# A change to a kernel

A Trainium2 kernel in raw Bass. Each change is traced through the code before it is run; then its result is given, and at the end why.

## The inputs

The reference program's inputs, by name, type and shape:

~~~text
L0_attn_a_X: float32 [8, 256, 128]
L0_attn_a_Wq: float32 [128, 256]
L0_attn_a_Wk: float32 [128, 256]
L0_attn_a_Wv: float32 [128, 256]
L0_attn_a_Wo: float32 [256, 128]
L0_attn_a_lambda_q1: float32 [16, 8]
L0_attn_a_lambda_k1: float32 [16, 8]
L0_attn_a_lambda_q2: float32 [16, 8]
L0_attn_a_lambda_k2: float32 [16, 8]
L0_attn_a_rms_scale: float32 [16]
L0_attn_b_Wq: float32 [128, 128]
L0_attn_b_Wk: float32 [128, 128]
L0_attn_b_Wv: float32 [128, 128]
L0_attn_b_Wo: float32 [128, 128]
L0_ffn_fc1_A: float32 [32, 128, 64]
L0_ffn_fc1_B: float32 [32, 64, 512]
L0_ffn_fc2_A: float32 [32, 512, 64]
L0_ffn_fc2_B: float32 [32, 64, 128]
L0_ffn_fc1_logits: float32 [32]
L0_ffn_fc2_logits: float32 [32]
~~~

## The kernel

This version passes the check below. Parts that the changes do not touch are left out, as marked.

~~~python
from contextlib import ExitStack
import numpy as np
import concourse.bass as bass
from concourse import mybir
F32 = mybir.dt.float32
BF16 = mybir.dt.bfloat16
I32 = mybir.dt.int32
ALU = mybir.AluOpType
ACT = mybir.ActivationFunctionType
AX = mybir.AxisListType.X
P = 128
SEQS, SEQ, D = 8, 256, 128
TILES = SEQS * SEQ // P
FIRST = 1
TPS = SEQ // P
HEADS, DH = 16, 8
DV = 2 * DH
ROOT_OF_INV_DV = 0.25
MAPS = 2 * HEADS
F = 512
FCH = F // P
PRIMS, R = 32, 64
KR = PRIMS * R // P
# ... lines 24 to 39 left out
HMAPS = GMAPS // 2
GROUPS = SEQS * MAPS // GMAPS
UMAPS = 4
UNITS = SEQS * MAPS // UMAPS
UPG = GMAPS // UMAPS
UPS = MAPS // UMAPS
SLOTS = 16
BANKS_U = 3
PROBS = 4
PARTS = 3
L_SHIFT, L_EXP, L_PV, L_OT, L_VAUG = 4, 6, 8, 9, 5
L_DEN, L_DIFF, L_SQ, L_MS, L_ROOT, L_NORM, L_OPT, L_OPROJ, L_STAT = 16, 17, 19, 19, 20, 21, 22, 23, 23
def live(index, count):
    return not isinstance(index, int) or 0 <= index < count
def past(value):
    return not isinstance(value, int) or value > 0
def hybrid_kernel(nc, X, Wq, Wk, Wv, Wo, lq1, lk1, lq2, lk2, rms_scale, bWq, bWk, bWv, bWo,
# ... lines 57 to 59 left out
    parts_dram = nc.dram_tensor("qk_parts", (SEQS, 2, COMPS + 1, P, SEQ), BF16, kind="Internal").ap()
    with ExitStack() as ctx:
# ... lines 62 to 65 left out
        ps = ctx.enter_context(nc.psum_tensor("ps", [P, 8, 512], F32))
        xs = sb("xs", [P, TILES, D])
        moments = sb("moments", [P, TILES, 2])
# ... lines 69 to 71 left out
        rstd = sb("rstd", [P, TILES])
# ... lines 73 to 75 left out
        ident = sb("ident", [P, P])
# ... lines 77 to 92 left out
        lam = sb("lam", [P, HEADS])
# ... lines 94 to 100 left out
        w1 = sb("w1", [P, F])
# ... lines 102 to 105 left out
        qk_parts = sb("qk_parts_sb", [P, PARTS, 2, COMPS, SEQ], BF16)
        qk_rest = sb("qk_rest", [P, 2, 2, 512])
        a1T = sb("a1T", [P, KR, P])
# ... lines 109 to 111 left out
        def carve(at, shape, dt=F32, parts=P):
            n = int(np.prod(shape))
            words = n if dt == F32 else n // 2
            ap = arena[0:parts, at:at + words]
            if dt != F32:
                ap = ap.bitcast(dt)
            names = "abcdef"[:len(shape)]
            if len(shape) > 1:
                ap = ap.rearrange(f"p ({' '.join(names)}) -> p {' '.join(names)}",
                                  **{k: s for k, s in zip(names[1:], shape[1:])})
            return ap, at + words
        a1, at = carve(0, (PRIMS * R,))
        b1, at = carve(at, (KR, F))
        a2, at = carve(at, (FCH, PRIMS, R))
        b2, at = carve(at, (KR, D))
        vaug, at = carve(0, (2, TPS, HEADS, DV + 1))
        rowmax, at = carve(at, (2, TPS, GMAPS))
        shift, at = carve(at, (2, SHIFT_ROWS, SEQ), BF16, GMAPS)
        probs, at = carve(at, (PROBS, BANKS_U, 512))
        ot_sb, at = carve(at, (2, SEQ))
        o_sb, at = carve(at, (2, TPS, MAPS, DV + 1))
        rden, at = carve(at, (TPS, MAPS))
        rden2, at = carve(at, (TPS, HEADS))
        o1, at = carve(at, (TPS, HEADS, DV))
        o2, at = carve(at, (TPS, HEADS, DV))
        o_n, at = carve(at, (TPS, HEADS, DV))
# ... lines 138 to 143 stand in the diff
            return ap.rearrange("p (h t) -> p h t", h=2)
        def stack_rows(slot, side, half, n):
            return stacks[TILE_ROWS * half:TILE_ROWS * half + n, slot, side]
        junk_columns = iter(range(16))
        def load_log_exp(act):
            nc.scalar.preload_act_table_set("natural_log_exp_and_others")
        def load_table(act, function):
            column = next(junk_columns)
            nc.scalar.activation(junk[:, column:column + 1], eps[:], function)
# ... lines 153 to 181 left out
        parts_out = [sem(f"parts_out{i}") for i in range(PARTS)]
# ... lines 183 to 195 left out
        acc_done = sem("acc_done")
        w12_done = sem("w12_done")
        def load_stack(eng, g, slot):
            half = slot % 2
            seq = g // 2
            row = GMAPS * SEQ
            whole = parts_dram[seq, half]
            for w, (q_at, k_at) in enumerate(WINDOWS):
                for h in range(2):
                    src = bass.AP(whole.tensor, whole.offset + q_at * P * SEQ + h * HMAPS * SEQ,
# ... lines 206 to 226 left out
        FGROUPS = 4 + KR
        X_BANK, PROJ_BANKS, ACC_BANK, FT_BANK = 0, (1, 2, 3, 7), 4, 5
        FACTORS = (((0, 1), ()), ((2,), (0,)), ((3,), (1,)), ((), (2,)), ((), (3,)), ((4, 5), ()),
# ... lines 230 to 264 left out
        def factors_tensor(pe, slot):
            def factor_transposes(i):
# ... lines 267 to 272 left out
                for j in range(4):
                    if i < 4:
                        c = 4 * i + j
                        src = a1[:, c * P:(c + 1) * P]
                    else:
                        src = a2[:, j, 2 * (i - 4):2 * (i - 3)].rearrange("p k r -> p (k r)")
# ... lines 279 to 298 left out
            ahead, behind = FACTORS[slot]
# ... lines 300 to 429 left out
        def project_vector(dve):
# ... lines 431 to 499 left out
            for b in range(SEQS):
# ... lines 501 to 511 left out
                if b == 4:
                    dve.wait_ge(acc_done, 4)
                    nc.vector.tensor_copy(w1[:], ps[:, ACC_BANK, :]).then_inc(w12_done, 1)
# ... lines 515 to 563 left out
        scoredT = sem("scoredT")
        exp_done = sem("exp_done")
        masked = sem("masked")
        pv_done = sem("pv_done")
        ot_copied = sem("ot_copied")
        ott_done = sem("ott_done")
        o_copied = sem("o_copied")
        rden_done = sem("rden_done")
        post = sem("post")
        sq_done = sem("sq_done")
        ms_raw = sem("ms_raw")
        ms_log = sem("ms_log")
        normed = sem("normed")
        nT_done = sem("nT_done")
        oT_done = sem("oT_done")
        oproj_done = sem("oproj_done")
        resid_done = sem("resid_done")
        st2_done = sem("st2_done")
# ... lines 582 to 588 stand in the diff
                for j in range(SLOTS):
                    emit(it, j)
                    if it == 0 and j <= HEAD_SLOTS:
                        head(j)
            for j in range(L_STAT - UPS + 1):
                amid(j)
# ... lines 595 to 600 stand in the diff
            return (SLOTS // UPS) * it + (j - lag) // UPS
        def shifts_before(it, j):
            return (SLOTS // UPG) * it + (j - L_SHIFT - 1) // UPG + 1
        def attend_sync(sp):
            sp.wait_ge(parts_out[1], 48)
# ... lines 606 to 616 left out
            for b in range(SEQS - PARTS, SEQS):
                sp.wait_ge(parts_out[b % PARTS], 48 * (b // PARTS + 1))
            for it in range(GROUPS // 4 - 1):
                for k in range(4):
                    g = 4 * it + k
                    store_shift(g + 1, (k + 1) % 4)
                    sp.wait_ge(scoredT, BANKS_U * UPG * (g + 1))
                    load_stack(sp, g + 4, k)
            for g in range(GROUPS - 4, GROUPS - 1):
                store_shift(g + 1, (g + 1) % 4)
# ... lines 627 to 633 stand in the diff
                        mrms.unsqueeze(2).to_broadcast([P, TPS * HEADS, DV]),
                        op=ALU.mult).then_inc(normed, 1)
            for started in (post, normed):
                pool.sem_inc(started, FIRST)
            def emit(it, j):
                n = unit(it, j, L_EXP)
                if live(n, UNITS):
                    r = (j - L_EXP) % PROBS
                    for s in range(BANKS_U):
                        pool.wait_ge(exp_done, BANKS_U * n + s + 1)
# ... lines 644 to 646 left out
                        else:
                            diag = probs[:, r, s, :].rearrange("p (m q) -> p m q", m=UMAPS)
                        nc.gpsimd.affine_select(out=diag, in_=diag, compare_op=ALU.is_ge, fill=0.0, base=0,
                                                pattern=[[0, 2 if s < 2 else UMAPS], [1, P]],
                                                channel_multiplier=-1).then_inc(masked, 1)
                        if s == 1:
                            normalise(it, j)
# ... lines 654 to 660 stand in the diff
                    pool.wait_ge(rden_done, b + 1)
                    if past(b):
                        pool.wait_ge(post, FIRST + 4 * b)
                        pool.wait_ge(normed, FIRST + b)
                    nc.gpsimd.tensor_tensor(rden2, rden.rearrange("p t (h c) -> p t h c", c=2)[:, :, :, 1],
                                            lam[:].unsqueeze(1).to_broadcast([P, TPS, HEADS]),
                                            op=ALU.mult).then_inc(post, 1)
                    nc.gpsimd.tensor_tensor(o1.rearrange("p t h d -> p (t h) d"), num[:, :, 0, 0:DV],
# ... lines 669 to 675 stand in the diff
                    nc.gpsimd.tensor_tensor(
                        o2.rearrange("p t h d -> p (t h) d"), num[:, :, 1, 0:DV],
                        rden2.rearrange("p t h -> p (t h)").unsqueeze(2).to_broadcast([P, TPS * HEADS, DV]),
                        op=ALU.mult).then_inc(post, 1)
                    pool.wait_ge(post, FIRST + 4 * b + 3)
                    nc.gpsimd.tensor_tensor(o1, o1, o2, op=ALU.subtract).then_inc(post, 1)
            turns(pool, emit, amid, lambda slot: None)
        def attend_scalar(act, amid):
            def emit(it, j):
                n = unit(it, j, L_EXP)
                g = group(it, j, L_SHIFT)
                if live(n, UNITS):
                    r = (j - L_EXP) % PROBS
                    if past(n - PROBS + 1):
                        act.wait_ge(pv_done, n - PROBS + 1)
                    for s in range(BANKS_U):
                        act.wait_ge(scoredT, BANKS_U * n + s + 1)
# ... lines 693 to 699 left out
                            inverse_root(it, j)
                if not live(n, UNITS) and (j - L_SHIFT) % UPG == 0 and live(g, GROUPS):
                    shift_high(it, j)
                if not live(n, UNITS):
# ... lines 704 to 717 stand in the diff
                    if u == 0 and past(b - 1):
                        act.wait_ge(post, FIRST + 4 * (b - 1))
                    src = ps[:, M_BANK, 0:TPS * P].rearrange("p (t m d) -> p t m d", t=TPS, m=UMAPS)
                    nc.scalar.copy(o_sb[:, v, :, UMAPS * u:UMAPS * u + UMAPS, :],
                                   src[:, :, :, 0:DV + 1]).then_inc(o_copied, 1)
                columns(it, j)
                b = seq(it, j, L_VAUG)
                if (j - L_VAUG) % UPS == 0 and live(b, SEQS):
                    if past(b - 1):
                        act.wait_ge(pv_done, UPS * (b - 1))
                    nc.scalar.copy(vaug[:, (j - L_VAUG) // UPS % 2].rearrange("p t h d -> p t (h d)"),
                                   values[:, bass.ds(TPS * b, TPS), :, :].rearrange("p t h d -> p t (h d)"))\
# ... lines 730 to 736 stand in the diff
                    nc.scalar.activation(o_n.rearrange("p t h d -> p (t h d)"),
                                         o1.rearrange("p t h d -> p (t h d)"), ACT.Square,
                                         scale=ROOT_OF_INV_DV).then_inc(sq_done, 1)
            def inverse_root(it, j):
                b = seq(it, j, L_ROOT)
                if (j - L_ROOT) % UPS == 0 and live(b, SEQS):
                    act.wait_ge(ms_raw, FIRST + b + 1)
                    nc.scalar.activation(msum, msum, ACT.Ln, bias=eps[:, 0:1]).then_inc(ms_log, 1)
                    act.wait_ge(ms_log, b + 1)
                    if past(b):
                        act.wait_ge(normed, FIRST + b)
# ... lines 748 to 754 stand in the diff
            def shift_high(it, j):
                g, k = group(it, j, L_SHIFT), (j - L_SHIFT) // UPG
                act.wait_ge(maxT_done, g + 1)
                if past(g - 1):
                    for h in range(2):
                        act.wait_ge(shift_in[(k - 2) % 4][h], 32 * (it + (k - 2) // 4 + 1))
                nc.scalar.activation(shift[:, k % 2, 0, :], ps[0:GMAPS, M_BANK, 0:SEQ], ACT.Copy,
                                     scale=-1.0).then_inc(shift_hi, 1)
            def head(slot):
                if slot < HEAD_SLOTS:
                    scale_factors_scalar(act, SEQS + slot)
                if slot == HEAD_SLOTS - 1:
                    act.wait_ge(acc_done, FGROUPS)
                    nc.scalar.copy(w2[:].rearrange("p a b -> p (a b)"), ps[:, ACC_BANK, :]).then_inc(w12_done, 1)
            turns(act, emit, amid, head)
        def attend_vector(dve, amid):
            for started in (ms_raw, resid_done, mom2_done, root):
                dve.sem_inc(started, FIRST)
            def shift_low(it, j):
                g = group(it, j, L_SHIFT)
                if (j - L_SHIFT) % UPG == 0 and live(g, GROUPS):
                    k = (j - L_SHIFT) // UPG
                    dve.wait_ge(shift_hi, g + 1)
                    nc.vector.scalar_tensor_tensor(
                        out=shift[:, k % 2, 1, :], in0=ps[0:GMAPS, M_BANK, 0:SEQ], scalar=-1.0,
                        in1=shift[:, k % 2, 0, :], op0=ALU.mult, op1=ALU.subtract).then_inc(shift_lo, 1)
            def residual(it, j):
                b = seq(it, j, L_OPROJ)
                if (j - L_OPROJ) % UPS == 0 and live(b, SEQS):
                    dve.wait_ge(oproj_done, b + 1)
                    x2 = xs[:, bass.ds(2 * b, 2), :].rearrange("p t d -> p (t d)")
                    nc.vector.tensor_tensor(x2, ps[:, M_BANK, 0:TPS * D], x2, op=ALU.add)\
                        .then_inc(resid_done, 1)
            def mean_squares(it, j):
                b = seq(it, j, L_MS)
                if (j - L_MS) % UPS == 0 and live(b, SEQS):
                    dve.wait_ge(sq_done, b + 1)
                    if past(b):
# ... lines 793 to 798 stand in the diff
                    uu, gs = j % UPG, j // UPG % 2
                    dve.wait_ge(scored, BANKS_U * n + 1)
                    carry_wait(dve, tick_dve)
                    for m in range(UMAPS):
                        block = ps[:, S_BANK, m * P:(m + 1) * P]
                        at = UMAPS * uu + m
# ... lines 805 to 810 left out
                    dve.wait_ge(scored, BANKS_U * (n + 1))
                    nc.vector.tensor_reduce(
                        out=rowmax[:, gs, 1, UMAPS * uu:UMAPS * (uu + 1)],
                        in_=ps[:, S_BANK + 1:S_BANK + 3, :].rearrange("p b (m k) -> p (b m) k", m=2),
                        axis=AX, op=ALU.max).then_inc(maxed, 2)
# ... lines 816 to 822 stand in the diff
                    v = (j - L_DEN) // UPS % 2
                    dve.wait_ge(o_copied, UPS * (b + 1))
# ... lines 825 to 830 stand in the diff
                    token_moments(dve, tick_dve, TPS * b, TPS, st2_done, mom2_done, b, FIRST)
            def head(slot):
                if slot < HEAD_SLOTS:
                    scale_factors_vector(dve, SEQS + slot)
                if slot == HEAD_SLOTS:
                    scaled_wait(dve, FGROUPS - 1)
                    nc.vector.memset(ps[:, O_BANK:O_BANK + 2, 0:SEQ], 0.0).then_inc(cleared, 1)
            turns(dve, emit, amid, head)
        def attend_tensor(pe, amid):
            pe.sem_inc(nT_done, FIRST)
            def scores_wait(it, j, s):
                n = unit(it, j, 0)
                slot = j // UPG % 4
                if live(n, UNITS):
                    if s == 0 and j % UPG == 0:
                        pe.wait_ge(stack_in[slot], 16 * 2 * len(WINDOWS) * (it + 1))
                    if past(n):
                        pe.wait_ge(maxed, BANKS_U * (n - 1) + s + 1)
# ... lines 849 to 870 left out
            def shifted_wait(it, j, s):
                n = unit(it, j, L_EXP)
                jj = j - L_EXP
                if live(n, UNITS):
                    if s == 0 and jj % 2 == 0:
                        pe.wait_ge(shift_in[jj // UPG % 4][jj % UPG // 2], 32 * (it + jj // SLOTS + 1))
                    if past(BANKS_U * n + s - 1):
                        pe.wait_ge(exp_done, BANKS_U * n + s - 1)
                    if n == 0 and s == 1:
                        pe.wait_ge(w12_done, 2)
            def shifted(it, j, s, m):
# ... lines 882 to 887 left out
                if s < 2:
                    last = nc.tensor.matmul(bank[:, m * SEQ:(m + 1) * SEQ], k[:, m0 + 2 * s + m, 0:P],
                                            q[:, m0 + 2 * s + m, :], start=True, stop=True)
                    if m == 1:
                        last.then_inc(scoredT, 1)
                else:
                    last = nc.tensor.matmul(bank[:, m * P:(m + 1) * P], k[:, m0 + m, P:SEQ],
                                            q[:, m0 + m, P:SEQ], start=True, stop=True)
                    if m == UMAPS - 1:
                        last.then_inc(scoredT, 1)
# ... lines 898 to 911 left out
            def weigh_values(it, j, t):
# ... lines 913 to 933 left out
                if t == 1:
                    last.then_inc(pv_done, 1)
            def emit(it, j):
# ... lines 937 to 941 left out
                if (j - L_SHIFT) % UPG == 0 and live(g, GROUPS):
                    k = (j - L_SHIFT) // UPG
                    pe.wait_ge(maxed, BANKS_U * UPG * (g + 1))
# ... lines 945 to 956 left out
                if live(n, UNITS):
# ... lines 958 to 960 left out
                    if (j - L_OPT - 1) % UPS == 0 and live(b, SEQS):
                        pe.wait_ge(oT_done, b + 1)
                    b = seq(it, j, L_OPROJ)
                    if (j - L_OPROJ) % UPS == 0 and live(b, SEQS):
                        pe.wait_ge(resid_done, FIRST + b + 1)
                    pe.wait_ge(ot_copied, n + 1)
                    if past(n):
                        pe.wait_ge(o_copied, n)
# ... lines 969 to 971 left out
                    last.then_inc(ott_done, 1)
                b = seq(it, j, L_OPT)
                if (j - L_OPT) % UPS == 0 and live(b, SEQS):
                    pe.wait_ge(normed, FIRST + b + 1)
                    transposes_copied(it, j + 1)
                    if past(b):
                        pe.wait_ge(resid_done, FIRST + b)
# ... lines 979 to 983 left out
                    last.then_inc(nT_done, 1)
            def transposes_copied(it, j):
                n = unit(it, j, L_OT)
                n = min(n, UNITS) if isinstance(n, int) else n
                if past(n):
                    pe.wait_ge(o_copied, n)
            def output_projection(it, j):
                b = seq(it, j, L_OPROJ)
                if (j - L_OPROJ) % UPS == 0 and live(b, SEQS):
                    pe.wait_ge(oT_done, b + 1)
                    transposes_copied(it, j)
                    for t in range(TPS):
                        for c in range(2):
                            last = nc.tensor.matmul(ps[:, M_BANK, t * D:(t + 1) * D], oT[:, t, c, :],
                                                    wo[:, c, :], start=(c == 0), stop=(c == 1))
                    last.then_inc(oproj_done, 1)
            def head(slot):
                if slot < HEAD_SLOTS:
                    factors_tensor(pe, SEQS + slot)
            turns(pe, emit, amid, head)
# ... lines 1004 to 1017 stand in the diff
                nc.scalar.activation(log_var[:, c], moments[:, c, 1], ACT.Ln, bias=eps[:, 0:1]).then_inc(S["log"], 1)
        def block_rstd(act, S, *blocks):
            for k in blocks:
                c = slice(BT * k, BT * k + BT)
                act.wait_ge(S["log"], k + 1)
                nc.scalar.activation(rstd[:, c], log_var[:, c], ACT.Exp, scale=-0.5).then_inc(S["rstd"], 1)
        def block_shift(dve, S, *blocks):
            for k in blocks:
                c = slice(BT * k, BT * k + BT)
                dve.wait_ge(S["rstd"], k + 1)
                nc.vector.scalar_tensor_tensor(out=shift_ln[:, c], in0=moments[:, c, 0], scalar=-1.0,
                                               in1=rstd[:, c], op0=ALU.mult, op1=ALU.mult).then_inc(S["ln"], 1)
# ... lines 1030 to 1032 left out
        def feed_rows_scalar(act, S, k):
            act.wait_ge(S["ln"], k + 1)
            if k >= 2:
                act.wait_ge(S["xT"], k - 1)
            for t in range(BT):
                last = normed_rows(act, f_xn[:, k % 2, t, :], BT * k + t)
            last.then_inc(S["xn"], 1)
        def feed_columns_scalar(act, S, k):
# ... lines 1041 to 1074 stand in the diff
            if k >= 2:
# ... lines 1076 to 1082 stand in the diff
        def feed_store_sync(sp):
            for k in range(TILES // BT):
                sp.wait_ge(F2["res"], k + 1)
                sp.dma_start(out_tiles[:, BT * k:BT * k + BT, :], xs[:, BT * k:BT * k + BT, :])\
                  .then_inc(F2["stored"], 16)
# ... lines 1088 to 1101 stand in the diff
        oT_l, at = carve(at, (2, TPS * P))
        names = ("log rstd ln xn xT xnT qkv neg exp phi v kv pre prod nd inv oraw o oT oTs out res st mom").split()
        L = {k: sem(f"l_{k}") for k in names}
        PROJ, SUM, BACK = 1, 2, 3
        def slots(eng, emit, amid):
# ... lines 1107 to 1116 left out
        def linear_gpsimd(pool, amid):
            pool.sem_inc(L["oraw"], FIRST)
            def emit(it, u):
                b, w = 2 * it + u - BACK, (u - BACK) % 2
                if live(b, SEQS):
                    pool.wait_ge(L["inv"], b + 1)
                    if past(b - 1):
                        pool.wait_ge(L["oT"], FIRST + b - 1)
# ... lines 1125 to 1129 left out
                    pool.wait_ge(L["oraw"], FIRST + b + 1)
# ... lines 1131 to 1134 left out
                if live(b, SEQS):
                    for t in range(TPS):
                        pool.wait_ge(L["phi"], TPS * b + t + 1)
# ... lines 1138 to 1142 left out
                        nc.gpsimd.tensor_tensor(
# ... lines 1144 to 1146 left out
                            .then_inc(L["kv"], 1)
                        nc.gpsimd.tensor_copy(kv[:, w, t, DH, :], phi[:, w, t, D:2 * D])\
                            .then_inc(L["kv"], 1)
            slots(pool, emit, amid)
        def linear_scalar(act, amid):
            def emit(it, u):
                b = 2 * it + u
                if live(b, SEQS):
                    if past(b - 1):
                        act.wait_ge(L["xT"], b - 1)
# ... lines 1157 to 1159 left out
                    last.then_inc(L["xn"], 1)
                b, w = 2 * it + u - PROJ, (u - PROJ) % 2
                if live(b, SEQS):
                    for t in range(TPS):
                        act.wait_ge(L["qkv"], TPS * b + t + 1)
                        if past(b - 1):
                            act.wait_ge(L["phi"], TPS * (b - 1))
                        nc.scalar.activation(low[:, w, t, :], ps[:, 1 + t, 0:2 * D], ACT.Relu,
                                             scale=-1.0).then_inc(L["neg"], 1)
                        if past(b - 1):
                            act.wait_ge(L["kv"], 2 * TPS * (b - 1))
                        nc.scalar.copy(vb[:, w, t, :], ps[:, 1 + t, 2 * D:3 * D]).then_inc(L["v"], 1)
# ... lines 1172 to 1187 left out
        def linear_vector(dve, amid):
# ... lines 1189 to 1220 left out
            def emit(it, u):
# ... lines 1222 to 1235 left out
                if live(b, SEQS):
                    dve.wait_ge(L["out"], FIRST + b + 1)
                    x2 = xs[:, bass.ds(2 * b, 2), :].rearrange("p t d -> p (t d)")
                    nc.vector.tensor_tensor(x2, ps[:, 7, 256:256 + TPS * D], x2, op=ALU.add)\
                        .then_inc(L["res"], 1)
                    dve.wait_ge(L["res"], b + 1)
                    token_moments(dve, tick_dve, TPS * b, TPS, L["st"], L["mom"], b, at=TPS + BT)
            slots(dve, emit, amid)
        def linear_tensor(pe, amid):
            pe.sem_inc(L["out"], FIRST)
            pe.sem_inc(L["oT"], FIRST)
            def running_sums(it, u, i):
                b, w = 2 * it + u - SUM, (u - SUM) % 2
                if live(b, SEQS):
                    t, e = i // EG, i % EG
                    pe.wait_ge(L["kv"], 2 * TPS * b + 2 * (t + 1))
                    if past(2 * EG * b + i - 3):
                        pe.wait_ge(L["prod"], 2 * EG * b + i - 3)
# ... lines 1254 to 1260 left out
            def emit(it, u):
                b, w = 2 * it + u - PROJ, (u - PROJ) % 2
                if live(b, SEQS):
                    for t in range(TPS):
                        pe.wait_ge(L["xnT"], b + 1)
                        if past(b):
                            pe.wait_ge(L["phi"], TPS * b)
# ... lines 1268 to 1274 left out
                if live(b, SEQS):
                    pe.wait_ge(L["xn"], b + 1)
                    if past(b):
                        pe.wait_ge(L["xnT"], b)
                    for t in range(TPS):
                        last = nc.tensor.transpose(ps[:, 0, t * P:(t + 1) * P], xn[:, u, t, :], ident[:])
                    last.then_inc(L["xT"], 1)
                running_sums(it, u, EG)
                b, w = 2 * it + u - BACK, (u - BACK) % 2
                if live(b, SEQS):
                    pe.wait_ge(L["o"], b + 1)
                    if past(b):
                        pe.wait_ge(L["res"], b)
                    for t in range(TPS):
                        last = nc.tensor.transpose(ps[:, 7, t * P:(t + 1) * P], o[:, w, t, :], ident[:])
                    last.then_inc(L["oT"], 1)
# ... lines 1291 to 1300 left out
        with nc.Block() as block:
# ... lines 1302 to 1306 left out
            @block.gpsimd
            def _(pool):
                project_gpsimd(pool)
                attend_gpsimd(pool, lambda slot: None)
                linear_gpsimd(pool, lambda slot: None)
# ... lines 1312 to 1364 stand in the diff
                        block_log(act, F2, 0, 1)
                        block_rstd(act, F2, 0, 1)
                    if slot == SEQS + 1:
                        feed_rows_scalar(act, F2, 0)
                        feed_rows_scalar(act, F2, 1)
                        feed_columns_scalar(act, F2, 0)
                        feed_columns_scalar(act, F2, 1)
                    if slot == SEQS + 2:
                        load_table(act, ACT.Gelu_apprx_tanh)
                        feed_gelu_scalar(act, F2, 0)
# ... lines 1375 to 1378 left out
                act.wait_ge(L["mom"], 2 * SEQS)
                block_log(act, F2, 2, 3)
                block_rstd(act, F2, 2, 3)
                feed_rows_scalar(act, F2, 2)
                feed_gelu_scalar(act, F2, 1)
                feed_columns_scalar(act, F2, 2)
                feed_rows_scalar(act, F2, 3)
                feed_gelu_scalar(act, F2, 2)
                feed_columns_scalar(act, F2, 3)
                feed_gelu_scalar(act, F2, 3)
# ... lines 1389 to 1412 stand in the diff
                project_vector(dve)
                attend_vector(dve, amid_attend)
                linear_vector(dve, amid_linear)
                dve.wait_ge(L["xn"], SEQS)
                block_shift(dve, F2, 2, 3)
                for k in range(BLOCKS):
                    feed_residual_vector(dve, F2, k)
# ... lines 1420 to 1453 stand in the diff
                        pe.wait_ge(L["phi"], TPS * SEQS)
                        feed_transpose_tensor(pe, F2, 0)
                        feed_transpose_tensor(pe, F2, 1)
                    if slot == SEQS + 2:
                        pe.wait_ge(L["prod"], 2 * EG * SEQS)
                        feed_up_tensor(pe, F2, 0)
# ... lines 1460 to 1465 left out
                pe.wait_ge(L["res"], SEQS)
# ... lines 1467 to 1495 left out
~~~

## The check

Each version is built for the chip and then run in the instruction-level simulator with its race detector on. The run must end, and the outputs must be finite and agree with the reference within bounds. A version can fail by a data race, a semaphore race, a deadlock, NaN or inf, wrong values, a read of memory that it has not written, or a refusal by the build. The simulator fills memory that was never written with NaN and refuses most reads of bytes that still belong to an earlier tile.

## Change 1, to the kernel above

~~~diff
--- before.py
+++ after.py
@@ -138,6 +138,7 @@
         msum, at = carve(at, (TPS * HEADS,))
         mrms, at = carve(at, (TPS * HEADS,))
         oT, at = carve(at, (TPS, 2, P))
+        late_end = at
         def part_of(u, side, part):
             return qk_parts[:, u, :, (Q_COMP, K_COMP)[side][part], :]
         def halves(ap):
@@ -582,7 +583,7 @@
         mom2_done = sem("mom2_done")
         root = sem("root")
         S_BANK, T_BANK, O_BANK, M_BANK = 0, 3, 5, 7
-        TAIL = UPS + 1
+        TAIL_PV = L_PV - 1
         TAIL_OUT = L_OPT - UPS
         def turns(eng, emit, amid, head):
             for it in range(UNITS // SLOTS):
@@ -595,6 +596,8 @@
                 emit(UNITS // SLOTS, j)
         def unit(it, j, lag):
             return SLOTS * it + j - lag
+        def in_tail(it):
+            return it == UNITS // SLOTS
         def group(it, j, lag):
             return (SLOTS // UPG) * it + (j - lag) // UPG
         def seq(it, j, lag):
@@ -627,7 +630,7 @@
         def attend_gpsimd(pool, amid):
             def normalise(it, j):
                 b = seq(it, j, L_NORM)
-                if (j - L_NORM) % UPS == 0 and live(b, SEQS):
+                if (j - L_NORM) % UPS == 0 and live(b, SEQS - 1):
                     pool.wait_ge(root, FIRST + b + 1)
                     nc.gpsimd.tensor_tensor(
                         o_n.rearrange("p t h d -> p (t h) d"), o1.rearrange("p t h d -> p (t h) d"),
@@ -654,7 +657,7 @@
                 else:
                     normalise(it, j)
                 b = seq(it, j, L_DEN)
-                if (j - L_DEN) % UPS == 0 and live(b, SEQS):
+                if (j - L_DEN) % UPS == 0 and live(b, SEQS - 1):
                     v = (j - L_DEN) // UPS % 2
                     num = o_sb[:, v].rearrange("p t (h c) d -> p (t h) c d", c=2)
                     inv = rden.rearrange("p t (h c) -> p (t h) c", c=2)
@@ -669,7 +672,7 @@
                                             inv[:, :, 0:1].to_broadcast([P, TPS * HEADS, DV]),
                                             op=ALU.mult).then_inc(post, 1)
                 b = seq(it, j, L_DIFF)
-                if (j - L_DIFF) % UPS == 0 and live(b, SEQS):
+                if (j - L_DIFF) % UPS == 0 and live(b, SEQS - 1):
                     v = (j - L_DIFF) // UPS % 2
                     num = o_sb[:, v].rearrange("p t (h c) d -> p (t h) c d", c=2)
                     pool.wait_ge(post, FIRST + 4 * b + 1)
@@ -704,14 +707,14 @@
                     squares(it, j)
                     inverse_root(it, j)
                 n = unit(it, j, L_PV)
-                if live(n, UNITS):
+                if live(n, UNITS) and not in_tail(it):
                     r = (j - L_PV) % 2
                     act.wait_ge(pv_done, n + 1)
                     if past(n - 1):
                         act.wait_ge(ott_done, n - 1)
                     nc.scalar.copy(ot_sb[:, r, :], ps[:, O_BANK + r, 0:SEQ]).then_inc(ot_copied, 1)
                 n = unit(it, j, L_OT)
-                if live(n, UNITS):
+                if live(n, UNITS) and not in_tail(it):
                     u, v = (j - L_OT) % UPS, (j - L_OT) // UPS % 2
                     act.wait_ge(ott_done, n + 1)
                     b = seq(it, j, L_OT)
@@ -730,7 +733,7 @@
                         .then_inc(vaug_done, 1)
             def squares(it, j):
                 b = seq(it, j, L_SQ)
-                if (j - L_SQ) % UPS == 0 and live(b, SEQS):
+                if (j - L_SQ) % UPS == 0 and live(b, SEQS - 1):
                     act.wait_ge(post, FIRST + 4 * b + 4)
                     if past(b):
                         act.wait_ge(nT_done, FIRST + b)
@@ -748,7 +751,7 @@
                     nc.scalar.activation(mrms, msum, ACT.Exp, scale=-0.5).then_inc(root, 1)
             def columns(it, j):
                 b = seq(it, j, L_OPT)
-                if (j - L_OPT) % UPS == 0 and live(b, SEQS):
+                if (j - L_OPT) % UPS == 0 and live(b, SEQS) and not in_tail(it):
                     act.wait_ge(nT_done, FIRST + b + 1)
                     nc.scalar.copy(oT.rearrange("p a b c -> p (a b c)"), ps[:, M_BANK, :])\
                         .then_inc(oT_done, 1)
@@ -793,6 +796,62 @@
                         dve.wait_ge(root, FIRST + b)
                     nc.vector.tensor_reduce(out=msum, in_=o_n.rearrange("p t h d -> p (t h) d"), axis=AX,
                                             op=ALU.add).then_inc(ms_raw, 1)
+            def copy_products(it, j):
+                n = unit(it, j, L_PV)
+                if live(n, UNITS):
+                    r = (j - L_PV) % 2
+                    dve.wait_ge(pv_done, n + 1)
+                    dve.wait_ge(ott_done, n - 1)
+                    nc.vector.tensor_copy(ot_sb[:, r, :], ps[:, O_BANK + r, 0:SEQ]).then_inc(ot_copied, 1)
+            def copy_outputs(it, j):
+                n = unit(it, j, L_OT)
+                if live(n, UNITS):
+                    u, v = (j - L_OT) % UPS, (j - L_OT) // UPS % 2
+                    dve.wait_ge(ott_done, n + 1)
+                    b = seq(it, j, L_OT)
+                    if u == 0:
+                        dve.wait_ge(post, FIRST + 4 * (b - 1))
+                    src = ps[:, M_BANK, 0:TPS * P].rearrange("p (t m d) -> p t m d", t=TPS, m=UMAPS)
+                    nc.vector.tensor_copy(o_sb[:, v, :, UMAPS * u:UMAPS * u + UMAPS, :],
+                                          src[:, :, :, 0:DV + 1]).then_inc(o_copied, 1)
+                b = seq(it, j, L_OPT)
+                if (j - L_OPT) % UPS == 0 and live(b, SEQS):
+                    dve.wait_ge(nT_done, FIRST + b + 1)
+                    nc.vector.tensor_copy(oT.rearrange("p a b c -> p (a b c)"), ps[:, M_BANK, :])\
+                        .then_inc(oT_done, 1)
+            def last_differences():
+                b = SEQS - 1
+                num = o_sb[:, b % 2].rearrange("p t (h c) d -> p (t h) c d", c=2)
+                inv = rden.rearrange("p t (h c) -> p (t h) c", c=2)
+                dve.wait_ge(rden_done, b + 1)
+                dve.wait_ge(normed, FIRST + b)
+                nc.vector.tensor_tensor(rden2, rden.rearrange("p t (h c) -> p t h c", c=2)[:, :, :, 1],
+                                        lam[:].unsqueeze(1).to_broadcast([P, TPS, HEADS]),
+                                        op=ALU.mult).then_inc(post, 1)
+                nc.vector.tensor_tensor(o1.rearrange("p t h d -> p (t h) d"), num[:, :, 0, 0:DV],
+                                        inv[:, :, 0:1].to_broadcast([P, TPS * HEADS, DV]),
+                                        op=ALU.mult).then_inc(post, 1)
+                dve.wait_ge(post, FIRST + 4 * b + 1)
+                nc.vector.tensor_tensor(
+                    o2.rearrange("p t h d -> p (t h) d"), num[:, :, 1, 0:DV],
+                    rden2.rearrange("p t h -> p (t h)").unsqueeze(2).to_broadcast([P, TPS * HEADS, DV]),
+                    op=ALU.mult).then_inc(post, 1)
+                dve.wait_ge(post, FIRST + 4 * b + 3)
+                nc.vector.tensor_tensor(o1, o1, o2, op=ALU.subtract).then_inc(post, 1)
+                dve.wait_ge(post, FIRST + 4 * b + 4)
+                dve.wait_ge(nT_done, FIRST + b)
+                nc.vector.scalar_tensor_tensor(out=o_n.rearrange("p t h d -> p (t h d)"),
+                                               in0=o1.rearrange("p t h d -> p (t h d)"), scalar=1.0 / DV,
+                                               in1=o1.rearrange("p t h d -> p (t h d)"),
+                                               op0=ALU.mult, op1=ALU.mult).then_inc(sq_done, 1)
+            def last_sequence(it, j):
+                b = seq(it, j, L_NORM)
+                if (j - L_NORM) % UPS == 0 and b == SEQS - 1:
+                    dve.wait_ge(root, FIRST + b + 1)
+                    nc.vector.tensor_tensor(
+                        o_n.rearrange("p t h d -> p (t h) d"), o1.rearrange("p t h d -> p (t h) d"),
+                        mrms.unsqueeze(2).to_broadcast([P, TPS * HEADS, DV]),
+                        op=ALU.mult).then_inc(normed, 1)
             def emit(it, j):
                 n = unit(it, j, 0)
                 if live(n, UNITS):
@@ -816,7 +875,10 @@
                     mean_squares(it, j)
                 else:
                     shift_low(it, j)
+                    copy_products(it, j)
                     residual(it, j)
+                    copy_outputs(it, j)
+                    last_sequence(it, j)
                     mean_squares(it, j)
                 b = seq(it, j, L_DEN)
                 if (j - L_DEN) % UPS == 0 and live(b, SEQS):
@@ -825,6 +887,8 @@
                     if past(b):
                         dve.wait_ge(post, FIRST + 4 * b)
                     nc.vector.reciprocal(rden, o_sb[:, v, :, :, DV]).then_inc(rden_done, 1)
+                if b == SEQS - 1 and (j - L_DEN) % UPS == 0:
+                    last_differences()
                 b = seq(it, j, L_STAT)
                 if (j - L_STAT) % UPS == 0 and live(b, SEQS):
                     dve.wait_ge(resid_done, FIRST + b + 1)
@@ -1004,14 +1068,19 @@
         BT = 4
         BLOCKS = TILES // BT
         SPB = BT // TPS
-        at = 0
-        hT, at = carve(at, (2, FCH, BT * P))
-        f_xn, at = carve(at, (2, BT, D))
-        f_xnT, at = carve(at, (2, BT * P))
-        feed_end = at
+        hT = qk_parts[:].rearrange("p u h c t -> p (u h c t)")[:, 0:4 * FCH * BT * P].bitcast(F32)\
+            .rearrange("p (k c t) -> p k c t", k=2, c=FCH)
+        feed_home = a1T[:].rearrange("p c d -> p (c d)").rearrange("p (u k t) -> p u k t", u=2, k=2)
+        f_xn, f_xnT = feed_home[:, 0].rearrange("p k (t d) -> p k t d", t=BT), feed_home[:, 1]
         def feed_sems(tag):
             return {k: sem(f"{tag}_{k}") for k in "log rstd ln xn xT xnT up gelu down res st mom stored".split()}
         F1, F2 = feed_sems("f1"), feed_sems("f2")
+        def columns_bank(S, k):
+            return k % 2 if S is F2 else 0 if k < BLOCKS - 1 else 7
+        def up_bank(S, k, c):
+            return 2 + c if S is F2 else 1 + c if k < BLOCKS - 1 else 3 + c
+        def down_bank(S, k):
+            return 6 + k % 2 if S is F2 else 5 + k % 2 if k < BLOCKS - 1 else 7
         def block_log(act, S, *blocks):
             for k in blocks:
                 c = slice(BT * k, BT * k + BT)
@@ -1041,34 +1110,50 @@
             act.wait_ge(S["xT"], k + 1)
             if k >= 2:
                 act.wait_ge(S["up"], FCH * (k - 1))
-            nc.scalar.copy(f_xnT[:, k % 2, :], ps[:, k % 2, :]).then_inc(S["xnT"], 1)
+            nc.scalar.copy(f_xnT[:, k % 2, :], ps[:, columns_bank(S, k), :]).then_inc(S["xnT"], 1)
         def feed_gelu_scalar(act, S, k):
             if k >= 2:
                 act.wait_ge(S["down"], k - 1)
             for c in range(FCH):
                 act.wait_ge(S["up"], FCH * k + c + 1)
-                nc.scalar.activation(hT[:, k % 2, c, :], ps[:, 2 + c, :], ACT.Gelu_apprx_tanh)\
+                nc.scalar.activation(hT[:, k % 2, c, :], ps[:, up_bank(S, k, c), :], ACT.Gelu_apprx_tanh)\
                     .then_inc(S["gelu"], 1)
+        def feed_rows_vector(dve, S, k):
+            dve.wait_ge(S["rstd"], k + 1)
+            if k >= 2:
+                dve.wait_ge(S["xT"], k - 1)
+            for t in range(BT):
+                tile = BT * k + t
+                last = nc.vector.tensor_scalar(f_xn[:, k % 2, t, :], xs[:, tile, :], moments[:, tile, 0:1],
+                                               rstd[:, tile:tile + 1], op0=ALU.subtract, op1=ALU.mult)
+            last.then_inc(S["xn"], 1)
+        def feed_columns_vector(dve, S, k):
+            dve.wait_ge(S["xT"], k + 1)
+            if k >= 2:
+                dve.wait_ge(S["up"], FCH * (k - 1))
+            nc.vector.tensor_copy(f_xnT[:, k % 2, :], ps[:, columns_bank(S, k), :]).then_inc(S["xnT"], 1)
         def feed_residual_vector(dve, S, k):
             x4 = xs[:, BT * k:BT * k + BT, :].rearrange("p t d -> p (t d)")
             dve.wait_ge(S["down"], k + 1)
-            nc.vector.tensor_tensor(x4, ps[:, 6 + k % 2, :], x4, op=ALU.add).then_inc(S["res"], 1)
+            nc.vector.tensor_tensor(x4, ps[:, down_bank(S, k), :], x4, op=ALU.add).then_inc(S["res"], 1)
             if S is F1:
                 dve.wait_ge(S["res"], k + 1)
                 token_moments(dve, tick_dve, BT * k, BT, S["st"], S["mom"], k, at=TPS)
         def feed_transpose_tensor(pe, S, k):
             pe.wait_ge(S["xn"], k + 1)
-            if k >= 2:
-                pe.wait_ge(S["xnT"], k - 1)
+            behind = 2 if S is F2 else 1
+            if k >= behind:
+                pe.wait_ge(S["xnT"], k + 1 - behind)
             for t in range(BT):
-                last = nc.tensor.transpose(ps[:, k % 2, t * P:(t + 1) * P], f_xn[:, k % 2, t, :], ident[:])
+                last = nc.tensor.transpose(ps[:, columns_bank(S, k), t * P:(t + 1) * P], f_xn[:, k % 2, t, :],
+                                           ident[:])
             last.then_inc(S["xT"], 1)
-        def feed_up_tensor(pe, S, k):
+        def feed_up_tensor(pe, S, k, chunks=range(FCH)):
             pe.wait_ge(S["xnT"], k + 1)
-            for c in range(FCH):
+            for c in chunks:
                 if k > 0:
                     pe.wait_ge(S["gelu"], FCH * (k - 1) + c + 1)
-                nc.tensor.matmul(ps[:, 2 + c, :], w1[:, c * P:(c + 1) * P], f_xnT[:, k % 2, :],
+                nc.tensor.matmul(ps[:, up_bank(S, k, c), :], w1[:, c * P:(c + 1) * P], f_xnT[:, k % 2, :],
                                  start=True, stop=True).then_inc(S["up"], 1)
         def feed_down_tensor(pe, S, k):
             pe.wait_ge(S["gelu"], FCH * (k + 1))
@@ -1076,7 +1161,7 @@
                 pe.wait_ge(S["res"], k - 1)
             for t in range(BT):
                 for c in range(FCH):
-                    last = nc.tensor.matmul(ps[:, 6 + k % 2, t * D:(t + 1) * D],
+                    last = nc.tensor.matmul(ps[:, down_bank(S, k), t * D:(t + 1) * D],
                                             hT[:, k % 2, c, t * P:(t + 1) * P], w2[:, c, :],
                                             start=(c == 0), stop=(c == FCH - 1))
             last.then_inc(S["down"], 1)
@@ -1088,14 +1173,13 @@
             sp.wait_ge(F2["stored"], 16 * TILES // BT)
         E1 = DH + 1
         EG = 3
-        at = feed_end
+        kv, at = carve(late_end, (2, TPS, E1, D))
+        prod, at = carve(at, (2, E1, D))
+        phi, at = carve(at, (2, TPS, 2 * D))
+        low, at = carve(0, (2, TPS, 2 * D))
         xn, at = carve(at, (2, TPS, D))
         xnT, at = carve(at, (2, TPS * P))
-        low, at = carve(at, (2, TPS, 2 * D))
-        phi, at = carve(at, (2, TPS, 2 * D))
         vb, at = carve(at, (2, TPS, D))
-        kv, at = carve(at, (2, TPS, E1, D))
-        prod, at = carve(at, (2, E1, D))
         nd, at = carve(at, (2, TPS, E1, HEADS))
         inv, at = carve(at, (2, TPS, HEADS))
         o, at = carve(at, (2, TPS, D))
@@ -1312,53 +1396,47 @@
             @block.scalar
             def _(act):
                 def amid_attend(slot):
-                    if slot == TAIL - 3:
+                    if slot == 1:
                         act.wait_ge(mom2_done, FIRST + 2 * SPB * 3)
                         block_log(act, F1, 0, 1, 2)
                         block_rstd(act, F1, 0, 1, 2)
-                    if slot == TAIL - 2:
-                        feed_rows_scalar(act, F1, 0)
-                        feed_rows_scalar(act, F1, 1)
-                    if slot == TAIL - 1:
-                        feed_columns_scalar(act, F1, 0)
-                        feed_columns_scalar(act, F1, 1)
+                    if slot == TAIL_PV - 1:
+                        for b in range(SEQS - PARTS, SEQS):
+                            act.wait_ge(parts_out[b % PARTS], 48 * (b // PARTS + 1))
                         load_table(act, ACT.Gelu_apprx_tanh)
-                    if slot == TAIL + 1:
                         feed_gelu_scalar(act, F1, 0)
+                    if slot == TAIL_PV + 1:
+                        feed_gelu_scalar(act, F1, 1)
+                    if slot == TAIL_PV + 2:
+                        feed_gelu_scalar(act, F1, 2)
                         load_log_exp(act)
                     if slot == TAIL_OUT:
-                        load_table(act, ACT.Gelu_apprx_tanh)
-                        feed_rows_scalar(act, F1, 2)
-                        feed_gelu_scalar(act, F1, 1)
-                        feed_columns_scalar(act, F1, 2)
-                    if slot == TAIL_OUT + 1:
-                        feed_gelu_scalar(act, F1, 2)
-                        load_log_exp(act)
+                        act.wait_ge(F1["mom"], 2)
+                        block_log(act, L, 0)
+                        block_rstd(act, L, 0)
                 def amid_linear(slot):
                     if slot == 0:
+                        act.wait_ge(L["ln"], 1)
+                    if slot == 1:
                         act.wait_ge(mom2_done, FIRST + 2 * SEQS)
                         block_log(act, F1, 3)
                         block_rstd(act, F1, 3)
-                        act.wait_ge(F1["mom"], 2)
-                        block_log(act, L, 0)
-                        block_rstd(act, L, 0)
-                        feed_rows_scalar(act, F1, 3)
-                        feed_columns_scalar(act, F1, 3)
-                        act.wait_ge(L["ln"], 1)
-                    if slot == 1:
                         act.wait_ge(F1["mom"], 2 * 2)
                         block_log(act, L, 1)
                         block_rstd(act, L, 1)
+                    if slot == 2:
+                        act.wait_ge(L["ln"], 2)
                         load_table(act, ACT.Gelu_apprx_tanh)
                         feed_gelu_scalar(act, F1, 3)
                         load_log_exp(act)
-                    if slot == 2:
-                        act.wait_ge(L["ln"], 2)
                     if slot == 3:
+                        act.wait_ge(F1["mom"], 2 * 3)
+                        block_log(act, L, 2)
+                        block_rstd(act, L, 2)
+                    if slot == 4:
                         act.wait_ge(F1["mom"], 2 * BLOCKS)
-                        block_log(act, L, 2, 3)
-                        block_rstd(act, L, 2, 3)
-                    if slot == 4:
+                        block_log(act, L, 3)
+                        block_rstd(act, L, 3)
                         act.wait_ge(L["ln"], BLOCKS)
                     if slot == SEQS:
                         act.wait_ge(L["mom"], 2 * SPB * 2)
@@ -1389,24 +1467,35 @@
             @block.vector
             def _(dve):
                 def amid_attend(slot):
-                    if slot == TAIL - 2:
-                        dve.wait_ge(scoredT, BANKS_U * UNITS)
-                        block_shift(dve, F1, 0, 1, 2)
-                    if slot == TAIL_OUT + 1:
+                    if slot == 2:
+                        dve.wait_ge(acc_done, FGROUPS)
+                        feed_rows_vector(dve, F1, 0)
+                    if slot == 3:
+                        feed_rows_vector(dve, F1, 1)
+                    if slot == 4:
+                        feed_columns_vector(dve, F1, 0)
+                        feed_rows_vector(dve, F1, 2)
+                    if slot == 5:
+                        feed_columns_vector(dve, F1, 1)
+                    if slot == TAIL_PV:
+                        feed_columns_vector(dve, F1, 2)
+                    if slot == TAIL_OUT:
                         feed_residual_vector(dve, F1, 0)
-                def amid_linear(slot):
-                    if slot == 0:
-                        block_shift(dve, F1, 3)
-                        dve.wait_ge(F1["xn"], 2)
                         block_shift(dve, L, 0)
                         feed_residual_vector(dve, F1, 1)
+                    if slot == TAIL_OUT + 1:
+                        feed_residual_vector(dve, F1, 2)
+                def amid_linear(slot):
+                    if slot == 1:
+                        feed_rows_vector(dve, F1, 3)
                         block_shift(dve, L, 1)
-                        feed_residual_vector(dve, F1, 2)
                     if slot == 2:
+                        feed_columns_vector(dve, F1, 3)
+                    if slot == 3:
+                        block_shift(dve, L, 2)
                         feed_residual_vector(dve, F1, 3)
-                    if slot == 3:
-                        dve.wait_ge(F1["xn"], BLOCKS)
-                        block_shift(dve, L, 2, 3)
+                    if slot == 4:
+                        block_shift(dve, L, 3)
                     if slot == SEQS:
                         dve.wait_ge(L["xn"], SPB * 2)
                         block_shift(dve, F2, 0, 1)
@@ -1420,34 +1509,40 @@
             @block.tensor
             def _(pe):
                 def amid_attend(slot):
-                    if slot == TAIL - 1:
+                    if slot == 3:
                         pe.wait_ge(maxed, BANKS_U * UNITS)
                         feed_transpose_tensor(pe, F1, 0)
+                    if slot == 4:
                         feed_transpose_tensor(pe, F1, 1)
-                    if slot == TAIL:
+                    if slot == 5:
+                        feed_up_tensor(pe, F1, 0, range(2))
+                    if slot == TAIL_PV - 1:
                         pe.wait_ge(exp_done, BANKS_U * UNITS)
+                        feed_up_tensor(pe, F1, 0, range(2, FCH))
+                        feed_transpose_tensor(pe, F1, 2)
+                    if slot == TAIL_PV + 1:
+                        feed_up_tensor(pe, F1, 1, range(2))
+                    if slot == TAIL_PV + 2:
+                        feed_up_tensor(pe, F1, 1, range(2, FCH))
                         pe.wait_ge(ot_copied, UNITS)
-                        feed_up_tensor(pe, F1, 0)
-                        feed_up_tensor(pe, F1, 1)
-                        feed_transpose_tensor(pe, F1, 2)
-                        pe.wait_ge(o_copied, UNITS)
                         feed_down_tensor(pe, F1, 0)
                         feed_up_tensor(pe, F1, 2)
+                        feed_down_tensor(pe, F1, 1)
+                    if slot == TAIL_OUT + 1:
+                        feed_down_tensor(pe, F1, 2)
                 def amid_linear(slot):
                     if slot == 0:
+                        pe.wait_ge(F1["xnT"], BLOCKS - 1)
+                    if slot == 1:
+                        pe.wait_ge(F1["gelu"], FCH * (BLOCKS - 1))
+                    if slot == 2:
                         pe.wait_ge(resid_done, FIRST + SEQS)
-                        feed_down_tensor(pe, F1, 1)
                         feed_transpose_tensor(pe, F1, 3)
-                        feed_down_tensor(pe, F1, 2)
-                        pe.wait_ge(F1["xnT"], BLOCKS)
-                    if slot == 1:
+                        pe.wait_ge(F1["res"], BLOCKS - 1)
                         feed_up_tensor(pe, F1, 3)
-                        pe.wait_ge(F1["gelu"], FCH * (BLOCKS - 1) + 1)
-                    if slot == 2:
+                        pe.wait_ge(F1["gelu"], FCH * BLOCKS)
+                    if slot == 3:
                         feed_down_tensor(pe, F1, 3)
-                        pe.wait_ge(F1["gelu"], FCH * BLOCKS)
-                        pe.wait_ge(F1["res"], BLOCKS - 1)
-                    if slot == 3:
                         pe.wait_ge(F1["res"], BLOCKS)
                     if slot == SEQS + 1:
                         pe.wait_ge(L["xnT"], SEQS)
~~~

### Trace

1. Hunks in order.
- `late_end` marks the arena end after `oT`.
- `TAIL` becomes `TAIL_PV = 7`; `TAIL_OUT` is 14; `in_tail` is added.
- gpsimd and scalar drop sequence 7's rescale, denominators, differences and squares.
- Scalar drops the tail copies of `ot_sb`, `o_sb` and `oT`.
- Vector gains them (`copy_products`, `copy_outputs`, `last_differences`, `last_sequence`).
- `hT` moves to `qk_parts`; `f_xn` and `f_xnT` move to `a1T`. Banks become functions of feed and block. F1 rows and columns move to vector.
- Linear buffers are re-carved from `late_end` and from 0.
- All `amid` schedules are rewritten.

2. Constants: UNITS 64, UPS 8, UPG 4, GROUPS 16. The tail is it=4, j=0..15, with `amid(j)` before `emit(4, j)`. Products: n = 56+j, j=0..7. Outputs: n = 55+j, j=0..8. `oT`: j=6 (b=6) and j=14 (b=7). Denominators: j=0 (b=6), j=8 (b=7). Root b=7 at j=12, norm at 13, residual and statistics at 15. Each dropped piece has exactly one vector counterpart.

3. Can `ot_copied` be raised to 56 by either engine? Scalar copies unit 55 at (3,15), vector unit 56 at (4,0), and vector's `ott_done >= 55` does not cover unit 55. However, `shift_low` precedes `copy_products` on vector and waits `shift_hi >= 16`. That increment comes from scalar's group 15 at (4,0), behind its copy of unit 55 on a strict FIFO queue (the Trainium skill's PSUM page). The same wait orders `o_copied` 55 before 56. `oT_done`: scalar's last is b=5 at (3,14), also earlier. Closed.

4. Shared `post` and `normed`. Pool leaves `post` = 1+4·7 = 29 and `normed` = 8. Vector waits `post >= 29` before the reciprocal and `normed >= 8` before writing `o1`. Its increments take `post` to 33. The wait for 30 covers `rden2`, the first of two in-order increments; 32 precedes the subtraction, 33 the square. `nT_done >= 8` frees `o_n` from b=6. Each same-engine read after write has its semaphore, as the VectorE page requires. Scale 1/16 on `o1*o1` equals `(0.25*o1)^2`. `last_sequence` waits `root >= 9`, which implies the reduction of `o_n` has finished.

5. Product and output copies. At j=7 vector waits `pv_done 64` and `ott_done 62`, then the b=6 residual, then copies output 62. PE's transpose of 62 waits `resid_done` 8, so this order agrees. At j=6 PE wants `o_copied 62` before the b=6 transposes; vector copies output 61 before waiting `nT_done 8`. At j=1, `post >= 25` frees `o_sb` half 1. At j=8 output 63 precedes the reciprocal. No cycle.

6. F1 early blocks. Scalar slot 1 waits `mom2_done 13`: six sequences, blocks 0 to 2, raised by vector at (3,15). Vector makes rows 0 at slot 2, rows 1 at 3, columns 0 and rows 2 at 4, columns 1 at 5, columns 2 at 7. PE transposes 0 at slot 3 after all `maxed`, 1 at 4 (`xnT >= 1`), 2 at 6 (`xnT >= 2`). Columns 2 needs `up >= 4`, complete in PE slot 6. Rows read `moments` and `rstd` after F1 `rstd`, which transitively follows the moments. Closed.

7. Banks. Chunks 0 and 1 go to banks 1,2 at slot 5; chunks 2 and 3 to banks 3,4 after `exp_done 192`. Down 0 and 1 use banks 5 and 6 after `ot_copied 64`. Scalar's gelu 0 is at slot 6, 1 at 8, 2 at 9; PE slot 9 issues the rest of up 1, down 0, up 2, down 1. Gelu 1 waits only `up 8`; gelu 2 waits `down 1` and `up 12`. Down 1 needs `gelu 8`. Down 2 at slot 15 waits `res >= 1`, raised at vector slot 14. This runs forward.

8. Activation tables: gelu loads at slot 6, after the last exp at j=5. The log/exp set returns at slot 9, before the root at j=12. Linear slot 2 loads gelu and restores log/exp. Closed.

9. Block 3. Scalar linear slot 1 makes the rstd after `mom2_done 17`, vector rows 3 follow, and PE slot 2 transposes into bank 7 after `resid_done 9`. Up 3 writes banks 3..6 after `res 3` and the earlier wait for `gelu 12`. PE waits `gelu 16` before sums start at slot 2. Down 3 reuses bank 7 at slot 3, and `res 4` precedes the linear use of bank 7. Banks 0 and 1,2 are released by `xnT 3` and `gelu 12`.

10. L shifts: 0 at vector slot 14 after scalar's `mom 2`; 1 at linear slot 1 (`mom 4`); 2 at slot 3 (`mom 6`); 3 at slot 4 (`mom 8`). Scalar waits `ln` 1, 2 and 4 before the rows that use them. F1 no longer reads `shift_ln`, so the dropped `F1["xn"]` waits guarded nothing that remains.

11. New homes. `a1T` holds 16·128 = 2048 words, exactly two row and two column buffers; vector waits `acc_done 20` first. `hT` needs 8192 bf16; `qk_parts` has 1536·COMPS, so COMPS must be at least 6, and its value is left out. The DMAs reading it are covered by `parts_out` 96, 144, 144 before gelu 0.

12. Arena, with two shift rows: `late_end` = 12704 words; `kv` ends at 17312, `prod` 19616, `phi` 20640. The largest earlier printed layout is a1+b1+a2+b2 = 20480. Does the arena hold 160 more? Its size is on a left-out line, so this stays an open risk. The buffers from 0 end at 4224, below the end of `probs` at 7808. Their attention readers finish before the PE work that scalar has already waited on.

13. Forecast: no printed race, cycle or arithmetic change is found. The riskiest new access is the handover of `ot_copied` between scalar and vector, closed by `dve.wait_ge(shift_hi, g + 1)`. What remains is hidden capacity: arena size and COMPS. A pass is the likelier result.

Verdict before the run: it passes the check (chance of passing: 66 in 100).

### Result

The version passed the check. It also gave the right result on a Trainium2 chip.

## Why change 1 passed

A near version deadlocked:

~~~text
DeadlockException: Deadlock detected!
simulate(): machine quiescent with 11 timeline(s) still parked — deadlock:
  Core 0: DVE waits for PE, PE waits for DVE.
  Core 0: DVE is stuck at I-3446 (TensorCopy, kernel.py:814): ott_done (Sem178) is 62 and must be >= 63. PE I-6974 (Matmult, kernel.py:1032) would add 1, but comes 2 instructions after I-6972, where PE is stuck; 1 more instruction would add to it.
  Core 0: PE is stuck at I-6972 (EventSemaphore, just before kernel.py:1032): resid_done (Sem189) is 7 and must be >= 8. DVE I-3448 (TensorTensor, kernel.py:789) would add 1, but comes 1 instruction after I-3446, where DVE is stuck; 1 more instruction would add to it.
[cut]
~~~

From that version to this one:

~~~diff
--- before.py
+++ after.py
@@ -797,5 +797,5 @@
                     nc.vector.tensor_reduce(out=msum, in_=o_n.rearrange("p t h d -> p (t h) d"), axis=AX,
                                             op=ALU.add).then_inc(ms_raw, 1)
-            def copies(it, j):
+            def copy_products(it, j):
                 n = unit(it, j, L_PV)
                 if live(n, UNITS):
@@ -804,4 +804,5 @@
                     dve.wait_ge(ott_done, n - 1)
                     nc.vector.tensor_copy(ot_sb[:, r, :], ps[:, O_BANK + r, 0:SEQ]).then_inc(ot_copied, 1)
+            def copy_outputs(it, j):
                 n = unit(it, j, L_OT)
                 if live(n, UNITS):
@@ -875,6 +876,7 @@
                 else:
                     shift_low(it, j)
-                    copies(it, j)
+                    copy_products(it, j)
                     residual(it, j)
+                    copy_outputs(it, j)
                     last_sequence(it, j)
                     mean_squares(it, j)
~~~

The easiest place to break is (4, 7) in the tail, where vector now does both the sequence-6 residual and the copies of products and transposed outputs.

Output unit there is 64+7-9 = 62, so `dve.wait_ge(ott_done, n + 1)` asks for 63. PE first reaches `pe.wait_ge(resid_done, FIRST + b + 1)` with b = 6, asking for 8, because M_BANK still holds that projection. In program order vector must therefore issue `residual(it, j)` before `copy_outputs(it, j)`. The product copy may stay before both: at j = 7 it waits only for `pv_done` 64 and `ott_done` 62, and the message shows vector already past it. PE's `pe.wait_ge(ot_copied, n + 1)` asks for 63 there, which the product copy at j = 6 has already supplied.

The near version did both copies in `copies(it, j)` ahead of the residual. Its message shows exactly this cycle: the TensorCopy I-3446 needs `ott_done` 63 and finds 62; PE's I-6972 needs `resid_done` 8 and finds 7; the residual I-3448 stands behind I-3446 on vector. Splitting the function removes the cycle.

The deciding rule is in the code's waits and each engine's program order; the message confirms it.

The trace in hindsight. Step 5 decided it: "then the b=6 residual, then copies output 62", paired with PE's wait for `resid_done` 8, is the order the near version lacked. Step 13 ranked the `ot_copied` handover higher, though the tested neighbour broke at step 5's place. Steps 11 and 12 left COMPS and the arena size open; the build and the passing run settle that both suffice. Step 12's 160 extra words and COMPS of at least 6 recount correctly. Step 3 rested on scalar issuing group 15's `shift_high` at (4, 0): unit 58 is still live there, so that call sits in left-out lines. The passing run fits the claim without showing those lines.

To carry over. When copies move to an engine that also frees their PSUM bank, check for each shared slot that the freeing instruction is issued before any copy whose producer waits for that release, and split a combined copy helper where its halves need different places.
